# The per-trip step-counting helper class of the fused token, attention, feed-forward and expert kernel

A Trainium2 kernel in raw Bass, reviewed for correctness before it was run.

## The reference

~~~python
import numpy as np
import jax
import jax.numpy as jnp
def _softmax(x, axis=-1):
    return jax.nn.softmax(x, axis=axis)
def _gelu(x):
    return jax.nn.gelu(x, approximate=True)
def _silu(x):
    return jax.nn.silu(x)
def _sigmoid(x):
    return jax.nn.sigmoid(x)
def _layernorm(x, axis=-1, eps=1e-05):
    m = jnp.mean(x, axis=axis, keepdims=True)
    v = jnp.var(x, axis=axis, keepdims=True)
    return (x - m) / jnp.sqrt(v + eps)
def _scatter_add(tgt, idx, src, axis=0):
    return tgt.at[idx].add(src)
def _segment_sum(src, seg, n):
    return jax.ops.segment_sum(src, seg, n)
kernel_name = 'mk_early_fusion_d2_tok_img1024_r4_89ab06'
def setup_inputs(seed: int=0):
    np.random.seed(seed)
    _w = jnp.asarray
    def _rec_inputs():
        import jax
        import jax.numpy as jnp
        _rk = jax.random.key(seed)
        x = jax.random.uniform(jax.random.fold_in(_rk, 1), (8, 3, 256, 256), jnp.float32, 0.0, 1)
        txt = 2.40575 + 1.24603 * jax.random.normal(jax.random.fold_in(_rk, 2), (8, 128, 256), jnp.float32)
        return (x, txt)
    x, txt = _rec_inputs()
    def _L0_tok_setup():
        import jax, jax.numpy as jnp
        import numpy as np
        _GRAY_W = (0.2989, 0.587, 0.114)
        key = jax.random.key(seed)
        x = jax.random.uniform(key, (32, 3, 256, 256), dtype=jnp.float32)
        sx = jnp.array([[-3.0, 0.0, 3.0], [-10.0, 0.0, 10.0], [-3.0, 0.0, 3.0]], dtype=jnp.float32)
        scharr = jnp.stack([sx, sx.T])[:, None, :, :]
        return {'x': x, 'scharr': scharr}
    _L0_tok_all = _L0_tok_setup()
    _L0_tok_in = {k: v for k, v in _L0_tok_all.items() if k in ('scharr',)}
    del _L0_tok_all
    def _L0_attn_setup():
        import jax, jax.numpy as jnp
        import numpy as np
        import math
        DIM = 256
        HEADS = 16
        HEAD_DIM = DIM // HEADS
        SCALE = math.sqrt(HEAD_DIM)
        def _heads(y, B, T):
            return y.reshape(B, T, HEADS, HEAD_DIM).transpose(0, 2, 1, 3)
        key = jax.random.key(seed)
        ks = jax.random.split(key, 7)
        B, T, C = (2, 512, DIM)
        w = 0.02
        return {'x': jax.random.normal(ks[0], (B, T, C), dtype=jnp.float32), 'W_Q': jax.random.normal(ks[1], (C, C), dtype=jnp.float32) * w, 'W_K': jax.random.normal(ks[2], (C, C), dtype=jnp.float32) * w, 'W_V': jax.random.normal(ks[3], (C, C), dtype=jnp.float32) * w, 'W_K_prime': jax.random.normal(ks[4], (C, C), dtype=jnp.float32) * w, 'W_O': jax.random.normal(ks[5], (C, C), dtype=jnp.float32) * w, 'alpha': jnp.float32(0.5)}
    _L0_attn_all = _L0_attn_setup()
    _L0_attn_in = {k: v for k, v in _L0_attn_all.items() if k in ('W_Q', 'W_K', 'W_V', 'W_K_prime', 'W_O', 'alpha')}
    del _L0_attn_all
    def _L0_ffn_setup():
        import jax, jax.numpy as jnp
        import numpy as np
        BLOCK = 16
        _GRID = jnp.array([0.0, 0.5, 1.0, 1.5, 2.0, 3.0, 4.0, 6.0], dtype=jnp.float32)
        _MID = jnp.array([0.25, 0.75, 1.25, 1.75, 2.5, 3.5, 5.0], dtype=jnp.float32)
        def fp4_quant_dequant(x):
            shape = x.shape
            xb = x.reshape(shape[:-1] + (shape[-1] // BLOCK, BLOCK))
            scale = jnp.max(jnp.abs(xb), axis=-1, keepdims=True) / 6.0
            scale = jnp.maximum(scale, jnp.float32(1e-12))
            xn = xb / scale
            idx = jnp.searchsorted(_MID, jnp.abs(xn))
            q = _GRID[idx] * jnp.sign(xn) * scale
            return q.reshape(shape)
        def fp4_linear(x, w):
            xq = fp4_quant_dequant(x)
            wq = fp4_quant_dequant(w)
            return jnp.einsum('bsk,nk->bsn', xq, wq)
        key = jax.random.key(seed)
        k1, k2, k3, k4 = jax.random.split(key, 4)
        H, I = (256, 704)
        x = jax.random.normal(k1, (4, 1024, H), dtype=jnp.float32)
        w_gate = jax.random.normal(k2, (I, H), dtype=jnp.float32) * 0.02
        w_up = jax.random.normal(k3, (I, H), dtype=jnp.float32) * 0.02
        w_down = jax.random.normal(k4, (H, I), dtype=jnp.float32) * 0.02
        return {'x': x, 'w_gate': w_gate, 'w_up': w_up, 'w_down': w_down}
    _L0_ffn_all = _L0_ffn_setup()
    _L0_ffn_in = {k: v for k, v in _L0_ffn_all.items() if k in ('w_gate', 'w_up', 'w_down')}
    del _L0_ffn_all
    def _L1_attn_setup():
        import jax, jax.numpy as jnp
        import numpy as np
        HEADS = 16
        DIM_HEAD = 64
        ANCHORS = 64
        DIM = 256
        INNER = HEADS * DIM_HEAD
        SCALE = DIM_HEAD ** (-0.5)
        key = jax.random.key(seed)
        ks = jax.random.split(key, 5)
        b, n = (8, 1024)
        x = jax.random.normal(ks[0], (b, n, DIM), dtype=jnp.float32)
        W_emb = jax.random.normal(ks[1], (2 * INNER, DIM), dtype=jnp.float32) * DIM ** (-0.5)
        W_anchor = jax.random.normal(ks[2], (ANCHORS, DIM_HEAD), dtype=jnp.float32) * DIM_HEAD ** (-0.5)
        W_out = jax.random.normal(ks[3], (DIM, INNER), dtype=jnp.float32) * INNER ** (-0.5)
        b_out = jnp.zeros((DIM,), dtype=jnp.float32)
        return {'x': x, 'W_emb': W_emb, 'W_anchor': W_anchor, 'W_out': W_out, 'b_out': b_out}
    _L1_attn_all = _L1_attn_setup()
    _L1_attn_in = {k: v for k, v in _L1_attn_all.items() if k in ('W_emb', 'W_anchor', 'W_out', 'b_out')}
    del _L1_attn_all
    def _L1_ffn_setup():
        import jax, jax.numpy as jnp
        import numpy as np
        HIDDEN = 256
        INTER = 1024
        N_EXPERTS = 8
        def geglu(x, w1, w2, w3):
            return jax.nn.gelu(x @ w1, approximate=False) * (x @ w2) @ w3
        key = jax.random.key(seed)
        ks = jax.random.split(key, 8)
        s = 0.02
        x = jax.random.normal(ks[0], (2, 512, HIDDEN), dtype=jnp.float32)
        w1s = jax.random.normal(ks[1], (HIDDEN, INTER), dtype=jnp.float32) * s
        w2s = jax.random.normal(ks[2], (HIDDEN, INTER), dtype=jnp.float32) * s
        w3s = jax.random.normal(ks[3], (INTER, HIDDEN), dtype=jnp.float32) * s
        W1 = jax.random.normal(ks[4], (N_EXPERTS, HIDDEN, INTER), dtype=jnp.float32) * s
        W2 = jax.random.normal(ks[5], (N_EXPERTS, HIDDEN, INTER), dtype=jnp.float32) * s
        W3 = jax.random.normal(ks[6], (N_EXPERTS, INTER, HIDDEN), dtype=jnp.float32) * s
        Wg = jax.random.normal(ks[7], (HIDDEN, N_EXPERTS), dtype=jnp.float32) * s
        return {'x': x, 'w1s': w1s, 'w2s': w2s, 'w3s': w3s, 'W1': W1, 'W2': W2, 'W3': W3, 'Wg': Wg}
    _L1_ffn_all = _L1_ffn_setup()
    _L1_ffn_in = {k: v for k, v in _L1_ffn_all.items() if k in ('w1s', 'w2s', 'w3s', 'W1', 'W2', 'W3', 'Wg')}
    del _L1_ffn_all
    return {'x': x, 'txt': txt, 'L0_tok_scharr': _L0_tok_in['scharr'], 'L0_attn_W_Q': _L0_attn_in['W_Q'], 'L0_attn_W_K': _L0_attn_in['W_K'], 'L0_attn_W_V': _L0_attn_in['W_V'], 'L0_attn_W_K_prime': _L0_attn_in['W_K_prime'], 'L0_attn_W_O': _L0_attn_in['W_O'], 'L0_attn_alpha': _L0_attn_in['alpha'], 'L0_ffn_w_gate': _L0_ffn_in['w_gate'], 'L0_ffn_w_up': _L0_ffn_in['w_up'], 'L0_ffn_w_down': _L0_ffn_in['w_down'], 'L1_attn_W_emb': _L1_attn_in['W_emb'], 'L1_attn_W_anchor': _L1_attn_in['W_anchor'], 'L1_attn_W_out': _L1_attn_in['W_out'], 'L1_attn_b_out': _L1_attn_in['b_out'], 'L1_ffn_w1s': _L1_ffn_in['w1s'], 'L1_ffn_w2s': _L1_ffn_in['w2s'], 'L1_ffn_w3s': _L1_ffn_in['w3s'], 'L1_ffn_W1': _L1_ffn_in['W1'], 'L1_ffn_W2': _L1_ffn_in['W2'], 'L1_ffn_W3': _L1_ffn_in['W3'], 'L1_ffn_Wg': _L1_ffn_in['Wg']}
def reference(x, txt, L0_tok_scharr, L0_attn_W_Q, L0_attn_W_K, L0_attn_W_V, L0_attn_W_K_prime, L0_attn_W_O, L0_attn_alpha, L0_ffn_w_gate, L0_ffn_w_up, L0_ffn_w_down, L1_attn_W_emb, L1_attn_W_anchor, L1_attn_W_out, L1_attn_b_out, L1_ffn_w1s, L1_ffn_w2s, L1_ffn_w3s, L1_ffn_W1, L1_ffn_W2, L1_ffn_W3, L1_ffn_Wg):
    import jax
    import jax.numpy as jnp
    def _L0_tok_ref(x, scharr):
        import jax, jax.numpy as jnp
        import numpy as np
        _GRAY_W = (0.2989, 0.587, 0.114)
        w = jnp.asarray(_GRAY_W, dtype=x.dtype)
        gray = jnp.einsum('bchw,c->bhw', x, w)[:, None]
        edges = jax.lax.conv_general_dilated(gray, scharr, window_strides=(1, 1), padding='SAME', dimension_numbers=('NCHW', 'OIHW', 'NCHW'))
        abs_edges = jnp.sqrt(jnp.square(edges))
        edge = abs_edges.sum(axis=1) / 2
        return edge
    def _L0_attn_ref(x, W_Q, W_K, W_V, W_K_prime, W_O, alpha):
        import jax, jax.numpy as jnp
        import numpy as np
        import math
        DIM = 256
        HEADS = 16
        HEAD_DIM = DIM // HEADS
        SCALE = math.sqrt(HEAD_DIM)
        def _heads(y, B, T):
            return y.reshape(B, T, HEADS, HEAD_DIM).transpose(0, 2, 1, 3)
        B, T, C = x.shape
        q = _heads(x @ W_Q.T, B, T)
        k = _heads(x @ W_K.T, B, T)
        v = _heads(x @ W_V.T, B, T)
        kp = _heads(x @ W_K_prime.T, B, T)
        scores = jnp.einsum('bhqd,bhkd->bhqk', q, k) / SCALE
        attn = jax.nn.softmax(scores, axis=-1)
        out_std = jnp.einsum('bhqk,bhkd->bhqd', attn, v)
        scores_p = jnp.einsum('bhqd,bhkd->bhqk', q, kp) / SCALE
        attn_p = jax.nn.softmax(scores_p, axis=-1)
        out_p = jnp.einsum('bhqk,bhkd->bhqd', attn_p, v)
        out = alpha * out_std + (1.0 - alpha) * out_p
        out = out.transpose(0, 2, 1, 3).reshape(B, T, C)
        return out @ W_O.T
    def _L0_ffn_ref(x, w_gate, w_up, w_down):
        import jax, jax.numpy as jnp
        import numpy as np
        BLOCK = 16
        _GRID = jnp.array([0.0, 0.5, 1.0, 1.5, 2.0, 3.0, 4.0, 6.0], dtype=jnp.float32)
        _MID = jnp.array([0.25, 0.75, 1.25, 1.75, 2.5, 3.5, 5.0], dtype=jnp.float32)
        def fp4_quant_dequant(x):
            shape = x.shape
            xb = x.reshape(shape[:-1] + (shape[-1] // BLOCK, BLOCK))
            scale = jnp.max(jnp.abs(xb), axis=-1, keepdims=True) / 6.0
            scale = jnp.maximum(scale, jnp.float32(1e-12))
            xn = xb / scale
            idx = jnp.searchsorted(_MID, jnp.abs(xn))
            q = _GRID[idx] * jnp.sign(xn) * scale
            return q.reshape(shape)
        def fp4_linear(x, w):
            xq = fp4_quant_dequant(x)
            wq = fp4_quant_dequant(w)
            return jnp.einsum('bsk,nk->bsn', xq, wq)
        gate = fp4_linear(x, w_gate)
        y = fp4_linear(x, w_up)
        h = jax.nn.silu(gate) * y
        return fp4_linear(h, w_down)
    def _L1_attn_ref(x, W_emb, W_anchor, W_out, b_out):
        import jax, jax.numpy as jnp
        import numpy as np
        HEADS = 16
        DIM_HEAD = 64
        ANCHORS = 64
        DIM = 256
        INNER = HEADS * DIM_HEAD
        SCALE = DIM_HEAD ** (-0.5)
        b, n, _ = x.shape
        emb = x @ W_emb.T
        qk, v = jnp.split(emb, 2, axis=-1)
        qk = qk.reshape(b, n, HEADS, DIM_HEAD).transpose(0, 2, 1, 3)
        v = v.reshape(b, n, HEADS, DIM_HEAD).transpose(0, 2, 1, 3)
        anchor_B = qk @ W_anchor.T * SCALE
        attn = jax.nn.softmax(anchor_B, axis=-1)
        s = jnp.sum(attn, axis=-2)
        recip = s ** (-1.0)
        recip = jnp.where(jnp.isinf(recip), 0.0, recip)
        out = jnp.einsum('bhna,bhnd->bhad', attn, v)
        out = recip[..., None] * out
        out = jnp.einsum('bhna,bhad->bhnd', attn, out)
        out = out.transpose(0, 2, 1, 3).reshape(b, n, INNER)
        return out @ W_out.T + b_out
    def _L1_ffn_ref(x, w1s, w2s, w3s, W1, W2, W3, Wg):
        import jax, jax.numpy as jnp
        import numpy as np
        HIDDEN = 256
        INTER = 1024
        N_EXPERTS = 8
        def geglu(x, w1, w2, w3):
            return jax.nn.gelu(x @ w1, approximate=False) * (x @ w2) @ w3
        B, T, C = x.shape
        xf = x.reshape(-1, C)
        shared = geglu(xf, w1s, w2s, w3s)
        logits = xf @ Wg
        idx = jnp.argmax(logits, axis=-1)
        final = jnp.zeros_like(xf)
        for e in range(N_EXPERTS):
            y = geglu(xf, W1[e], W2[e], W3[e])
            final = final + jnp.where((idx == e)[:, None], y, 0.0)
        return (shared + final).reshape(B, T, C)
    h = _L0_tok_ref(x, L0_tok_scharr)
    h = jnp.concatenate([h, txt], axis=1)
    h = h + _L0_attn_ref(_layernorm(h, axis=-1), L0_attn_W_Q, L0_attn_W_K, L0_attn_W_V, L0_attn_W_K_prime, L0_attn_W_O, L0_attn_alpha)
    h = h + _L0_ffn_ref(_layernorm(h, axis=-1), L0_ffn_w_gate, L0_ffn_w_up, L0_ffn_w_down)
    h = h + _L1_attn_ref(_layernorm(h, axis=-1), L1_attn_W_emb, L1_attn_W_anchor, L1_attn_W_out, L1_attn_b_out)
    h = h + _L1_ffn_ref(_layernorm(h, axis=-1), L1_ffn_w1s, L1_ffn_w2s, L1_ffn_w3s, L1_ffn_W1, L1_ffn_W2, L1_ffn_W3, L1_ffn_Wg)
    return h
_drawn_inputs = setup_inputs
def setup_inputs(seed=0):
    import zlib
    import numpy as np
    out = dict(_drawn_inputs(seed))
    spreads = {'L1_attn_b_out': (0.0, 0.1)}
    factors = {'L0_attn_W_Q': 8.0,
     'L0_attn_W_K': 8.0,
     'L0_attn_W_V': 7.912,
     'L0_attn_W_K_prime': 8.0,
     'L0_attn_W_O': 8.0,
     'L0_ffn_w_gate': 5.289,
     'L0_ffn_w_up': 5.319,
     'L0_ffn_w_down': 5.199,
     'L1_attn_W_anchor': 39.825,
     'L1_ffn_w1s': 4.537,
     'L1_ffn_w2s': 4.436,
     'L1_ffn_w3s': 4.435,
     'L1_ffn_W1': 4.53,
     'L1_ffn_W2': 4.411,
     'L1_ffn_W3': 4.403,
     'L1_ffn_Wg': 4.729}
    for name, (base, spread) in spreads.items():
        noise = np.random.default_rng([zlib.crc32(name.encode()), seed]).standard_normal(out[name].shape)
        drawn = base * np.exp(spread * noise) if base else spread * noise
        out[name] = jnp.asarray(drawn.astype(out[name].dtype))
    for name, factor in factors.items():
        out[name] = (out[name] * factor).astype(out[name].dtype)
    return out
~~~

## The kernel before

This version passed the check below.

Parts that the change does not touch are left out, as marked.

~~~python
from contextlib import ExitStack
import concourse.bass as bass
from concourse import mybir
F32 = mybir.dt.float32
BF16 = mybir.dt.bfloat16
U32 = mybir.dt.uint32
I32 = mybir.dt.int32
ALU = mybir.AluOpType
ACT = mybir.ActivationFunctionType
AX = mybir.AxisListType
P = 128
B = 8
C = 256
KC = C // P
IMG = 256
TXT = 128
T = IMG + TXT
TT = T // P
NT = B * TT
EPS = 1e-5
GRAY = (0.2989, 0.587, 0.114)
class Signal:
    def __init__(self, G, nc, name, per=0):
        self.sem = nc.alloc_semaphore(name=name)
        G["semaphores"].append(self.sem)
        self.per = per
    def at(self, i, n):
        return i * self.per + n
def end_stage(nc, G):
    nc.clear_and_free_semaphores(G["semaphores"])
    nc.all_engine_barrier()
    G["semaphores"] = []
def wait_all(eng, *waits):
    values = [eng.snap(eng.to_reg(signal.at(i, n))) for signal, i, n in waits]
    for (signal, _, _), value in zip(waits, values):
        eng.wait_ge(signal.sem, value)
class Steps:
    def __init__(self, eng, signal, i):
        self.eng, self.signal, self.i, self.n = eng, signal, i, 0
    def did(self, instruction):
        instruction.then_inc(self.signal.sem, 1)
        self.n += 1
    def settle(self):
        self.eng.wait_ge(self.signal.sem, self.signal.at(self.i, self.n))
    def end(self):
        assert self.n == self.signal.per, (self.n, self.signal.per)
def constants(nc, ctx, G):
    G["ident"] = ctx.enter_context(nc.sbuf_tensor("ident", [P, P], F32))
    G["eps"] = ctx.enter_context(nc.sbuf_tensor("eps", [P, 1], F32))
    G["h"] = ctx.enter_context(nc.sbuf_tensor("h", [P, NT, C], F32))
    G["mv"] = ctx.enter_context(nc.sbuf_tensor("mv", [P, NT, 2], F32))
    G["rstd"] = ctx.enter_context(nc.sbuf_tensor("rstd", [P, NT], F32))
    G["bn"] = ctx.enter_context(nc.sbuf_tensor("bn", [P, NT, 6], F32))
def tokenize(nc, G, x, txt, scharr):
    ident, h, eps = G["ident"], G["h"], G["eps"]
    OFFS = (-1, 0, 1, 1 - P, P - 1)
    with ExitStack() as ctx:
        def sb(name, shape, dt=F32):
            return ctx.enter_context(nc.sbuf_tensor(name, shape, dt))
        def sig(name, per=0):
            return Signal(G, nc, name, per)
        taps = sb("taps", [P, 2, 3, 3])
        masks = sb("masks", [P, 5, P])
        band = sb("band", [P, 2, 3, 3, P])
        pix = sb("pix", [P, 2, 3, 2, IMG])
        gray = sb("gray", [P, 2, 2, IMG + 2])
        mag = sb("mag", [P, 2, 2, 2, IMG])
        ps = ctx.enter_context(nc.psum_tensor("ps_tok", [P, 4, 512], F32))
        taps_in, text_in = sig("taps_in"), sig("text_in")
        pix_in = [sig(f"pix_in{u}", 16) for u in range(2)]
        masks_done, ident_done = sig("masks_done"), sig("ident_done")
        bands_done = sig("bands_done")
        gray_step = [sig(f"gray_step{u}", 3) for u in range(2)]
        edges_done = [sig(f"edges_done{u}", 1) for u in range(2)]
        mag_done = [sig(f"mag_done{u}", 2) for u in range(2)]
        h_done = [sig(f"h_edge{u}", 1) for u in range(2)]
        borders = sig("borders")
        with nc.Block() as block:
            @block.sync
            def _(sp):
                sp.dma_start(taps[:], scharr.rearrange("f o a b -> (f o a b)").partition_broadcast(P)
                             .rearrange("p (f a b) -> p f a b", f=2, a=3)).then_inc(taps_in.sem, 16)
                sp.dma_start(h[:].rearrange("p (b t) c -> p b t c", t=TT)[:, :, 2, :],
                             txt.rearrange("b p c -> p b c")).then_inc(text_in.sem, 16)
                with sp.Fori(0, B // 2) as i:
                    for u in range(2):
                        sp.wait_ge(gray_step[u].sem, gray_step[u].at(i, 0))
                        for ch in range(3):
                            sp.dma_start(pix[:, u, ch], x[2 * i + u, ch].rearrange("(a p) c -> p a c", p=P)
                                         ).then_inc(pix_in[u].sem, 16)
                sp.wait_ge(taps_in.sem, 16)
                sp.wait_ge(text_in.sem, 16)
            @block.gpsimd
            def _(pool):
                pool.memset(ident[:], 0.0).then_inc(masks_done.sem, 1)
                pool.memset(masks[:], 0.0).then_inc(masks_done.sem, 1)
                pool.wait_ge(masks_done.sem, 2)
                pool.affine_select(ident[:], ident[:], [[-1, P]], ALU.not_equal, 1.0, base=0,
                                   channel_multiplier=1).then_inc(ident_done.sem, 1)
                for n, off in enumerate(OFFS):
                    pool.affine_select(masks[:, n], masks[:, n], [[-1, P]], ALU.not_equal, 1.0, base=-off,
                                       channel_multiplier=1).then_inc(masks_done.sem, 1)
                pool.wait_ge(ident_done.sem, 1)
            @block.vector
            def _(dve):
                dve.memset(eps[:], EPS).then_inc(borders.sem, 1)
                for u in range(2):
                    for c in (0, IMG + 1):
                        dve.memset(gray[:, u, :, c:c + 1], 0.0).then_inc(borders.sem, 1)
                dve.wait_ge(taps_in.sem, 16)
                dve.wait_ge(masks_done.sem, 2 + len(OFFS))
                n = 0
                for f in range(2):
                    for kx in range(3):
                        def tap(ky):
                            return taps[:, f, ky, kx:kx + 1]
                        main = band[:, f, kx, 0]
                        dve.tensor_scalar(main, masks[:, 0], tap(0), None, ALU.mult).then_inc(bands_done.sem, 1)
                        dve.tensor_scalar(band[:, f, kx, 1], masks[:, 3], tap(2), None, ALU.mult).then_inc(bands_done.sem, 1)
                        dve.tensor_scalar(band[:, f, kx, 2], masks[:, 4], tap(0), None, ALU.mult).then_inc(bands_done.sem, 1)
                        n += 3
                        for ky in (1, 2):
                            dve.wait_ge(bands_done.sem, n)
                            dve.scalar_tensor_tensor(main, masks[:, ky], tap(ky), main, ALU.mult, ALU.add
                                                     ).then_inc(bands_done.sem, 1)
                            n += 1
                dve.wait_ge(borders.sem, 5)
                with dve.Fori(0, B // 2) as i:
                    for u in range(2):
                        g = gray[:, u, :, 1:IMG + 1]
                        dve.wait_ge(pix_in[u].sem, 48 * i + 48)
                        dve.wait_ge(edges_done[u].sem, edges_done[u].at(i, 0))
                        dve.tensor_scalar(g, pix[:, u, 0], GRAY[0], None, ALU.mult).then_inc(gray_step[u].sem, 1)
                        for ch in (1, 2):
                            dve.wait_ge(gray_step[u].sem, gray_step[u].at(i, ch))
                            dve.scalar_tensor_tensor(g, pix[:, u, ch], GRAY[ch], g, ALU.mult, ALU.add
                                                     ).then_inc(gray_step[u].sem, 1)
                    for u in range(2):
                        dve.wait_ge(mag_done[u].sem, mag_done[u].at(i, 2))
                        dve.tensor_tensor(h[:, bass.ds((2 * i + u) * TT, 2), :], mag[:, u, 0], mag[:, u, 1], ALU.add
                                          ).then_inc(h_done[u].sem, 1)
            @block.tensor
            def _(pe):
                pe.wait_ge(bands_done.sem, 30)
                with pe.Fori(0, B // 2) as i:
                    for u in range(2):
                        pe.wait_ge(gray_step[u].sem, gray_step[u].at(i, 3))
                        pe.wait_ge(mag_done[u].sem, mag_done[u].at(i, 0))
                        for f in range(2):
                            out = ps[:, 2 * u + f].rearrange("p (a c) -> p a c", a=2)
                            for kx in range(3):
                                g = gray[:, u, :, kx:kx + IMG]
                                pe.matmul(out, band[:, f, kx, 0], g, start=(kx == 0), stop=False)
                                pe.matmul(out[:, 0], band[:, f, kx, 1], g[:, 1], start=False, stop=False)
                                mm = pe.matmul(out[:, 1], band[:, f, kx, 2], g[:, 0], start=False, stop=(kx == 2))
                        mm.then_inc(edges_done[u].sem, 1)
            @block.scalar
            def _(act):
                with act.Fori(0, B // 2) as i:
                    for u in range(2):
                        act.wait_ge(edges_done[u].sem, edges_done[u].at(i, 1))
                        act.wait_ge(h_done[u].sem, h_done[u].at(i, 0))
                        for f in range(2):
                            act.activation(mag[:, u, f].rearrange("p a c -> p (a c)"), ps[:, 2 * u + f], ACT.Abs,
                                           scale=0.5).then_inc(mag_done[u].sem, 1)
def layernorm_stats(nc, G, name):
    h, mv, rstd, bn, eps = G["h"], G["mv"], G["rstd"], G["bn"], G["eps"]
    with ExitStack() as ctx:
        stats_done = Signal(G, nc, name + "_stats")
        aggr_done = Signal(G, nc, name + "_aggr")
        root_done = Signal(G, nc, name + "_root")
        rstd_done = Signal(G, nc, name + "_rstd")
        with nc.Block() as block:
            @block.vector
            def _(dve):
                with dve.Fori(0, NT) as t:
                    dve.bn_stats(bn[:, t], h[:, t]).then_inc(stats_done.sem, 1)
                dve.wait_ge(stats_done.sem, NT)
                for t in range(NT):
                    dve.bn_aggr(mv[:, t], bn[:, t]).then_inc(aggr_done.sem, 1)
                dve.wait_ge(root_done.sem, 1)
                dve.reciprocal(rstd[:], rstd[:]).then_inc(rstd_done.sem, 1)
                dve.wait_ge(rstd_done.sem, 1)
            @block.scalar
            def _(act):
                act.wait_ge(aggr_done.sem, NT)
                act.activation(rstd[:], mv[:, :, 1], ACT.Sqrt, bias=eps[:]).then_inc(root_done.sem, 1)
H0, D0 = 16, C // 16
QUAD = 4
SLOT = 2 * D0
SLOTS = ((0, 0), (1, 0), (2, 0), (0, 1), (1, 1), (0, 2))
NS = len(SLOTS) * D0
KINDS = 2
def attention0(nc, G, wq, wk, wv, wkp, wo, alpha):
    h, mv, rstd, ident = G["h"], G["mv"], G["rstd"], G["ident"]
    scratch = nc.dram_tensor("parts_dram", [3, 3, C, T], BF16, kind="Internal").ap()
    WQ, WK, WKP, WV, WO = range(5)
    UNITS = H0 * KINDS
    GROUPS = UNITS // QUAD
    with ExitStack() as ctx:
        def sb(name, shape, dt=F32):
            return ctx.enter_context(nc.sbuf_tensor(name, shape, dt))
        def sig(name, per=0):
            return Signal(G, nc, name, per)
        wT = sb("wT", [P, 5, KC, C])
        al = sb("al", [P, KINDS])
        xn = sb("xn", [P, TT, C])
        xT = sb("xT", [P, KC, T])
        parts = sb("parts", [P, 3, 3, KC, T], BF16)
        rest = sb("rest", [P, KC, T])
        qs = sb("qs", [P, H0, T], BF16)
        ks = sb("ks", [P, KINDS, H0, T], BF16)
        vp = sb("vp", [P, TT, H0, SLOT])
        mx = sb("mx", [P, KINDS * H0 * TT])
        mneg = sb("mneg", [P, 2, P], BF16)
        prob = sb("prob", [P, 2, QUAD, TT, T])
        osb = sb("osb", [P, GROUPS, T])
        rec = sb("rec", [P, TT, H0 // QUAD, KINDS, QUAD])
        y2 = sb("y2", [P, 2, H0 // QUAD, QUAD, D0])
        y = sb("y", [P, TT, C])
        yT = sb("yT", [P, KC, T])
        ps = ctx.enter_context(nc.psum_tensor("ps_a0", [P, 8, 512], F32))
        psf = ps[:].rearrange("p a b -> p (a b)")
        w_in, alpha_in = sig("w0_in"), sig("alpha_in")
        wTd, wTe = sig("w0_turned"), sig("w0_copied")
        al_done, vp_ready, ks_ready, vz = sig("al_done"), sig("vp_ready"), sig("ks_ready"), sig("vz")
        with nc.Block() as block:
            wn = [prob[:].rearrange("p a b c d -> p (a b c d)")[:, n * KC * C:(n + 1) * KC * C]
                  .rearrange("p (a c) -> p a c", a=KC) for n in range(5)]
            @block.sync
            def _(sp):
                for n, w in enumerate((wq, wk, wkp, wv, wo)):
                    sp.dma_start(wn[n], w.rearrange("(a p) c -> p a c", p=P)).then_inc(w_in.sem, 16)
                sp.dma_start(al[:, 0:1], alpha.rearrange("(a b) -> a b", b=1).partition_broadcast(P)
                             .rearrange("p a b -> p (a b)")).then_inc(alpha_in.sem, 16)
            @block.tensor
            def _(pe):
                pe.wait_ge(w_in.sem, 80)
                for n in range(5):
                    for k in range(KC):
                        for a in range(KC):
                            mm = pe.transpose(ps[:, n, k * C + a * P:k * C + (a + 1) * P],
                                              wn[n][:, a, k * P:(k + 1) * P], ident[:])
                    mm.then_inc(wTd.sem, 1)
            @block.scalar
            def _(act):
# ... lines 247 to 455 left out
BLOCK = 16
# ... lines 457 to 460 left out
EXPONENT = 0x7F800000
MAGIC = 1.5 * 2.0 ** 22
SHRINK = 1.0 - 2.0 ** -24
# ... lines 464 to 485 left out
def ffn0(nc, G, wgate, wup, wdown):
    h, mv, rstd, ident = G["h"], G["mv"], G["rstd"], G["ident"]
    with ExitStack() as ctx:
        def sb(name, shape, dt=F32):
            return ctx.enter_context(nc.sbuf_tensor(name, shape, dt))
        def sig(name, per=0):
            return Signal(G, nc, name, per)
        wguT = sb("wguT", [P, 2, KC, PAD0])
        wdT = sb("wdT", [P, IT0, C])
        ps = ctx.enter_context(nc.psum_tensor("ps_f0", [P, 8, 512], F32))
        psf = ps[:].rearrange("p a b -> p (a b)")
        with ExitStack() as own:
            def sb1(name, shape, dt=F32):
                return own.enter_context(nc.sbuf_tensor(name, shape, dt))
            NGU = IT0 * C
            W = 2 * NGU + KC * PAD0
# ... lines 502 to 508 left out
            FULL = INTER0 // P
            REST = INTER0 - FULL * P
# ... lines 511 to 519 left out
            with nc.Block() as block:
# ... lines 521 to 548 left out
                def _(act):
                    n = 0
                    for flat, count in out_flat:
                        for k in range(0, count, 4):
                            act.wait_ge(turned.sem, n + 1)
                            act.copy(flat[:, k * P:(k + 4) * P], ps[:, n % 8]).then_inc(copied.sem, 1)
# ... lines 555 to 703 left out
PAIRS = H1 // 2
IN1 = H1 * D1
ANCH = H1 * A1
TINY = 1.1754943508222875e-38
def attention1(nc, G, wemb, wanc, wout, bout):
    h, mv, rstd, ident = G["h"], G["mv"], G["rstd"], G["ident"]
    with ExitStack() as ctx:
        def sb(name, shape, dt=F32):
            return ctx.enter_context(nc.sbuf_tensor(name, shape, dt))
        def sig(name, per=0):
            return Signal(G, nc, name, per)
        wsT = sb("wsT", [P, KC, ANCH])
        wvT = sb("wvT", [P, KC, IN1])
# ... lines 717 to 719 left out
        ps = ctx.enter_context(nc.psum_tensor("ps_a1", [P, 8, 512], F32))
        psf = ps[:].rearrange("p a b -> p (a b)")
        bo_in, zeros = sig("bo_in"), sig("oT_zero")
        with ExitStack() as own:
            def sb1(name, shape, dt=F32):
                return own.enter_context(nc.sbuf_tensor(name, shape, dt))
# ... lines 726 to 740 left out
            with nc.Block() as block:
# ... lines 742 to 783 left out
                def _(act):
                    n = 0
                    for flat, count in outs:
                        for k in range(count):
                            act.wait_ge(turned.sem, n + 1)
                            act.copy(flat[:, k * 512:(k + 1) * 512], ps[:, 4 + n % 4]).then_inc(copied.sem, 1)
# ... lines 790 to 808 left out
        bias_done, h_done = sig("bias_a1", 1), sig("h_a1", TT)
        def for_images(eng, turn):
            with eng.Fori(0, B // 2 - 1) as j:
                for b in range(2):
                    turn(2 * j + b, b, True)
# ... lines 814 to 1004 left out
HALVES = 2
HALF1 = INTER1 // HALVES
SLOTS1 = NT + E8
ROUND = 1.5 * 2.0 ** 23
class SlotSignals:
    def __init__(self, G, nc, name):
        def sig(what, per):
            return Signal(G, nc, name + what, per)
        self.x_in = sig("x_in", 1)
        self.xt_done = sig("xt_done", 1)
# ... lines 1015 to 1022 left out
def experts(nc, G, w1s, w2s, w3s, W1, W2, W3, Wg):
    h, mv, rstd, ident = G["h"], G["mv"], G["rstd"], G["ident"]
    xs_dram = nc.dram_tensor("grouped_x", [(SLOTS1 + 1) * P, C], F32, kind="Internal").ap()
    ys_dram = nc.dram_tensor("grouped_y", [SLOTS1 * P, C], F32, kind="Internal").ap()
    with ExitStack() as ctx:
        def sb(name, shape, dt=F32):
            return ctx.enter_context(nc.sbuf_tensor(name, shape, dt))
        def sig(name, per=0):
            return Signal(G, nc, name, per)
        w12 = sb("w12", [P, 2, 2, KC, INTER1])
        w3 = sb("w3", [P, 2, IT1, C])
        wg = sb("wg", [P, KC, E8])
        xall = sb("xall", [P, NT, C])
        ps = ctx.enter_context(nc.psum_tensor("ps_e", [P, 8, 512], F32))
# ... lines 1037 to 1174 left out
        SH = SlotSignals(G, nc, "sh_")
        RT = SlotSignals(G, nc, "rt_")
# ... lines 1177 to 1180 left out
        got_used = [sig(f"got_used{b}", TT) for b in range(2)]
        def for_experts(eng):
            with eng.Fori(0, E8 // 2) as j:
                for u in range(2):
                    e = 2 * j + u
                    first = eng.value_load(start_i[0:1, bass.ds(e, 1)], min_val=0, max_val=SLOTS1)
                    last = eng.value_load(start_i[0:1, bass.ds(e + 1, 1)], min_val=0, max_val=SLOTS1)
                    yield j, u, first, last
        with nc.Block() as block:
# ... lines 1190 to 1279 left out
            def _(act):
                with act.Fori(0, NT) as s:
                    act_slot(act, SH, s)
                for j, u, first, last in for_experts(act):
                    with act.Fori(first, last) as s:
                        act_slot(act, RT, s)
            def dve_turned(dve, S, count):
                dve.wait_ge(S.xt_done.sem, count)
                dve.tensor_copy(xT[:].rearrange("p k t -> p (k t)"), ps[:, 4, 0:C]).then_inc(S.xT_done.sem, 1)
            def dve_slot(dve, S, s, more):
# ... lines 1290 to 1334 left out
def early_fusion(nc, x, txt, scharr, wq, wk, wv, wkp, wo, alpha, wgate, wup, wdown, wemb, wanc, wout, bout,
                 w1s, w2s, w3s, W1, W2, W3, Wg, out):
    with ExitStack() as ctx:
        G = {"semaphores": []}
# ... lines 1339 to 1354 left out
_INS = ['x', 'txt', 'L0_tok_scharr', 'L0_attn_W_Q', 'L0_attn_W_K', 'L0_attn_W_V', 'L0_attn_W_K_prime',
# ... lines 1356 to 1358 left out
_OUTS = [((B, T, C), 'float32')]
def kernel(**inputs):
# ... lines 1361 to 1366 left out
    for name in _INS:
# ... lines 1368 to 1371 left out
        args.append(nc.dram_tensor(f"in_{name}_dram", a.shape, _mybir.dt.from_np(a.dtype), kind="ExternalInput").ap())
    for i, (shape, dtype) in enumerate(_OUTS):
        dt = _mybir.dt.from_np(_np.dtype(dtype))
        args.append(nc.dram_tensor(f"out_{i}_dram", shape, dt, kind="ExternalOutput").ap())
# ... lines 1376 to 1380 left out
~~~

## The change

`Steps` pairs an engine with a `Signal` and a trip index. It increments the semaphore once per instruction, lets the engine wait for everything it has counted so far, and asserts at the end that the count equals the signal's `per`. This version names the held object `count` instead of `signal`, in the constructor parameter and in the attribute, so that the class reads as a counter. The arithmetic and the instructions emitted are meant to stay as they were.

~~~diff
--- before.py
+++ after.py
@@ -34,17 +34,17 @@
     values = [eng.snap(eng.to_reg(signal.at(i, n))) for signal, i, n in waits]
     for (signal, _, _), value in zip(waits, values):
         eng.wait_ge(signal.sem, value)
 class Steps:
-    def __init__(self, eng, signal, i):
-        self.eng, self.signal, self.i, self.n = eng, signal, i, 0
+    def __init__(self, eng, count, i):
+        self.eng, self.count, self.i, self.n = eng, count, i, 0
     def did(self, instruction):
-        instruction.then_inc(self.signal.sem, 1)
+        instruction.then_inc(self.count.sem, 1)
         self.n += 1
     def settle(self):
-        self.eng.wait_ge(self.signal.sem, self.signal.at(self.i, self.n))
+        self.eng.wait_ge(self.count.sem, self.count.at(self.i, self.n))
     def end(self):
-        assert self.n == self.signal.per, (self.n, self.signal.per)
+        assert self.n == self.count.per, (self.n, self.count.per)
 def constants(nc, ctx, G):
     G["ident"] = ctx.enter_context(nc.sbuf_tensor("ident", [P, P], F32))
     G["eps"] = ctx.enter_context(nc.sbuf_tensor("eps", [P, 1], F32))
     G["h"] = ctx.enter_context(nc.sbuf_tensor("h", [P, NT, C], F32))
~~~

## The check

The check is the build for the chip, then a run in the instruction-level simulator with its race detector on. The run must end, and the outputs must be finite and agree with the reference within bounds. The ways it can end:

A. it passes
B. a data race: two accesses to the same memory (SBUF, PSUM or DRAM) that nothing orders, a PSUM bank conflict among them
C. a semaphore race: a wait that different increments can meet, or an increment or clear that is not ordered with a wait and can change what the wait sees
D. deadlock or hang: instructions wait on each other for ever, whether the build finds the cycle, the simulator stops, or the run times out
E. NaN or inf turns up in an output or on the way
F. wrong values: finite, but they differ from the reference by more than the check allows
G. a read of memory that was never written or still holds another tile's data, or an access out of bounds
H. the build refuses the kernel: no space, an operand or instruction that the hardware rules do not allow, or a check of the builder such as low-precision accumulation
I. the chip stops the program with an error

## The review, before the run

**What the change can alter.** Only `Steps` differs. The constructor still takes three positional arguments in the same order, `(self, eng, count, i)`, and stores the same four values, with `self.n` starting at 0. All three methods follow the new name: `did` uses `self.count.sem`, `settle` uses `self.count.sem` and `self.count.at(self.i, self.n)`, and `end` compares `self.n` with `self.count.per`. No `self.signal` is left in the class. `count` does not collide with a method, since those are `did`, `settle` and `end`.

**Emitted instructions.** `did` still attaches `then_inc(..., 1)` to the instruction itself, so the increment fires on that instruction's completion. `settle` still waits for `i * per + n` through `Signal.at`, which is untouched. For a signal with `per = 3` in trip 2, after two `did` calls, both versions wait for 2·3 + 2 = 8. `end` still fails the build if a trip makes other than `per` increments. With the same instruction stream, every semaphore total, wait value and ordering edge matches the version that passed.

**Neighbouring names.** `wait_all` unpacks `for signal, i, n in waits` into locals and calls `signal.at(i, n)`. Those are `Signal` objects, not `Steps`, so the rename does not reach them. `Signal` keeps `sem`, `per` and `at`. Variables called `count` in `for flat, count in out_flat`, `for flat, count in outs` and `dve_turned(dve, S, count)` are locals or parameters, and an attribute on an object cannot shadow them.

**Unchanged stages, checked where visible.**
- `bands_done`: 2 filters × 3 columns × (3 + 2) = 30 increments, and the tensor engine waits for 30. The inner waits use the running `n`, which also advances by 5 per pair.
- `masks_done`: 2 memsets + 5 selects = 7, against `2 + len(OFFS)` = 7.
- `borders`: 1 + 4 = 5, against 5.
- `pix_in[u]`: three transfers of 16 give 48 per trip. The wait is `48 * i + 48`, so it needs the full increments of all three. A refill of `pix` waits for `gray_step[u].at(i, 0)` = 3i, which covers all three gray reads of the previous trip.
- `ps` in the tokenizer: slots `2 * u + f` give four separate banks. The next trip's matmuls wait for `mag_done[u].at(i, 0)` = 2i, which covers both Abs reads.
- `mag`: overwritten only after `h_done[u].at(i, 0)`. `gray` is overwritten only after `edges_done[u].at(i, 0)`.
- Layer norm: `stats_done` and `aggr_done` each reach `NT` = 24, and each is waited for at `NT`. The Sqrt and the reciprocal are ordered by `root_done`.

**Shapes, memory and numerics.** No allocation, access pattern, dtype, bank or constant moves. Uninitialised reads, space and rounding stay as in the version that passed.

**Place of least trust.** The callers of `Steps` lie in parts left out of the excerpt. A caller reading `.signal` from a `Steps` object, or constructing it with `signal=` as a keyword, would raise an AttributeError or TypeError while the kernel is being built. A subclass that uses `self.signal` would do the same.

The visible text has no such use, and the old class needed no outside access to the attribute because its three methods cover increment, wait and final check. This suspicion rests on omitted lines, so it keeps a small chance. It would surface as a failed build and not as a race or wrong numbers.

**Semaphore races and hangs.** With the expressions unchanged, a wrong semaphore or a wrong threshold would require `count` to name a different object from the one passed in, and `self.count = count` rules that out.

Chances: A 95%, B 0.5%, C 0.5%, D 0.5%, E 0.2%, F 0.6%, G 0.2%, H 2.4%, I 0.1%.
Forecast: A.

## The result

The version passed the check.

## Why

The change renames one attribute and one constructor parameter of `Steps`. The passing run fits what the code shows: the new class does what the old one did, so the instruction stream should be the one that had already passed.

**Completeness of the rename.** The constructor stores `self.eng, self.count, self.i, self.n = eng, count, i, 0`. `did` reads `self.count.sem`, `settle` reads `self.count.sem` and `self.count.at(self.i, self.n)`, and `end` reads `self.count.per`. A forgotten `self.signal` in `did`, in `settle` or in the comparison that `end` asserts would have raised an AttributeError at its first call, while the kernel was being built.

**The number waited for.** `at` still returns `i * self.per + n`, and `self.n` is still a separate Python integer. With `per` = 3 and two calls of `did` in trip 2, `settle` waits for 2·3 + 2 = 8. The name `count` invites a slip: `self.count += 1` in place of `self.n += 1` would apply `+=` to a `Signal`, which defines no addition, and fail at the first call. A threshold of `self.n + 1` would be worse. Where no other engine raises the signal, `settle` would then wait for an increment that its own engine issues only after the wait, so the engine would stop for ever. Neither variant was run.

**The trip offset.** `at` assumes that every earlier trip gave exactly `per` increments. `assert self.n == self.count.per` checks that, for the increments made through `did`, in each emitted body that calls `end`, and it compares the same two numbers as before.

**Neighbouring names.** `wait_all` unpacks its own local `signal` from tuples of `Signal` objects. The loops `for flat, count in out_flat` and `for flat, count in outs` bind local names, which an attribute on an object cannot disturb.

**The riskiest visible buffers, all unchanged.**
- `pix`: three transfers share `pix_in[u]`, and the vector engine waits for all of them with `48 * i + 48`. A refill waits for `gray_step[u].at(i, 0)` = 3i, so no later transfer can fill up the count early. A wait for 16 would have let reads start before all the data had landed.
- `gray`: it is overwritten after `edges_done[u].at(i, 0)` = i, and each in-place step waits for the one before through `gray_step[u].at(i, ch)`.
- `ps`: the four slots `2 * u + f` are one bank each. They are rewritten after `mag_done[u].at(i, 0)` = 2i, which covers both `ACT.Abs` reads of the trip before.
- `mag`: it is overwritten after `h_done[u].at(i, 0)` = i.
- `band`: 6 pairs of five steps give 30 increments, and the tensor engine waits for 30.

**What stays open.** The callers of `Steps` are in lines left out above. The pass shows that no caller reached in building and running the kernel reads the old attribute name or passes the keyword `signal=`. It says nothing of code that this build does not reach. The orderings inside the left-out stages rest on the passing runs before and after the change, not on a reading of their lines.

## On a chip

Not run on a chip. The code gives no reason for the rename to change a single instruction, but real activation accuracy stays open: the Trainium skill, "ScalarE: Activation LUTs", gives `sqrt` a loose generation budget and advises measuring it, and `layernorm_stats` uses `ACT.Sqrt`. Nothing shown settles whether the outputs stay within bounds there.

## The review in hindsight

The forecast was right. The deciding step was to follow the renamed attribute through all four methods and conclude "No `self.signal` is left in the class", together with the unchanged formula checked at 2·3 + 2 = 8.

The review also placed the remaining risk correctly: an outside reader of `.signal` or a `signal=` keyword in the lines left out, which would fail during the build. The pass closes that for the code that was built.

One sentence claims a little more than it can: the old class "needed no outside access to the attribute because its three methods cover increment, wait and final check". Methods that cover the need do not prove that no caller reaches past them. The review kept 2.4% on H for this, so the forecast did not suffer.

The counts for the tokenizer and the layer norm were correct. They could not decide the case, since no line shown in those two stages uses `Steps`.

## What to carry to other kernels

For a rename in a helper that emits increments and waits, check every method of the class, then every outside reader and keyword caller; a missed read or keyword in Python fails when it is evaluated at build time, unless the old name still exists on the object. Then confirm with numbers that thresholds and per-trip totals come from the same expressions as before. Check also that each increment and each wait is still on the same semaphore and at the same place in its engine's stream, and that no allocation or access pattern moved; equal thresholds alone do not show that the orderings of the version that passed carry over.
